# A change to a kernel

A Trainium2 kernel in raw Bass. Each change is traced through the code before it is run; then its result is given, and at the end why.

## The inputs

The reference program's inputs, by name, type and shape:

~~~text
x: float32 [8, 256, 128]
ctx_1024: float32 [8, 256, 128]
mask_B_ik0: int32 [8]
mask_BxS2_bk0: bool [8, 256]
L0_attn_q_w: float32 [128, 128]
L0_attn_k_w: float32 [128, 128]
L0_attn_v_w: float32 [128, 128]
L0_attn_o_w: float32 [128, 128]
L0_attn_q_b: float32 [128]
L0_attn_k_b: float32 [128]
L0_attn_v_b: float32 [128]
L0_attn_o_b: float32 [128]
L0_attn_ln_q_g: float32 [128]
L0_attn_ln_q_b: float32 [128]
L0_attn_ln_k_g: float32 [128]
L0_attn_ln_k_b: float32 [128]
L0_attn_ln_v_g: float32 [128]
L0_attn_ln_v_b: float32 [128]
L0_attn_beta_param: float32 [16]
L0_xattn_wq: float32 [128, 128]
L0_xattn_bq: float32 [128]
L0_xattn_wk: float32 [128, 128]
L0_xattn_bk: float32 [128]
L0_xattn_wv: float32 [128, 128]
L0_xattn_bv: float32 [128]
L0_xattn_wo: float32 [128, 128]
L0_xattn_bo: float32 [128]
L0_xattn_pos_bias: float32 [256, 256]
L0_xattn_gamma: float32 [128]
L0_xattn_beta: float32 [128]
L0_xattn_w1: float32 [128, 512]
L0_xattn_b1: float32 [512]
L0_xattn_w2: float32 [512, 128]
L0_xattn_b2: float32 [128]
L0_ffn_router_w: float32 [8, 128]
L0_ffn_rg: float32 [8, 128, 512]
L0_ffn_ru: float32 [8, 128, 512]
L0_ffn_rd: float32 [8, 512, 128]
L0_ffn_sg: float32 [128, 1024]
L0_ffn_su: float32 [128, 1024]
L0_ffn_sd: float32 [1024, 128]
L1_attn_q_w: float32 [128, 128]
L1_attn_k_w: float32 [128, 128]
L1_attn_v_w: float32 [128, 128]
L1_attn_conv_q_w: float32 [128, 4]
L1_attn_conv_k_w: float32 [128, 4]
L1_attn_conv_v_w: float32 [128, 4]
L1_attn_b_w: float32 [128, 8]
L1_attn_mix_w: float32 [128, 8]
L1_attn_mix_b: float32 [8]
L1_attn_mix_bias: float32 [8]
L1_attn_o_norm_w: float32 [16]
L1_attn_o_w: float32 [128, 128]
L1_xattn_w_q: float32 [1024, 128]
L1_xattn_b_q: float32 [1024]
L1_xattn_w_k: float32 [1024, 128]
L1_xattn_b_k: float32 [1024]
L1_xattn_w_v: float32 [1024, 128]
L1_xattn_b_v: float32 [1024]
L1_xattn_w_o: float32 [128, 1024]
L1_xattn_b_o: float32 [128]
L1_ffn_gate_w: float32 [8, 128]
L1_ffn_gate_b: float32 [8]
L1_ffn_w1: float32 [8, 128, 256]
L1_ffn_b1: float32 [8, 256]
L1_ffn_w2: float32 [8, 256, 128]
L1_ffn_b2: float32 [8, 128]
L2_attn_slope_rate: float32 [8, 1, 1]
L2_attn_qkvu_w: float32 [512, 128]
L2_attn_qkvu_b: float32 [512]
L2_attn_out_w: float32 [128, 128]
L2_attn_out_b: float32 [128]
L2_attn_theta: float32 [8, 1, 16]
L2_xattn_rms_scale: float32 [128]
L2_xattn_q_w: float32 [4, 128, 32]
L2_xattn_kv_w: float32 [2, 1, 128, 32]
L2_xattn_out_w: float32 [4, 32, 128]
L2_ffn_clip_x: float32 [1]
L2_ffn_clip_down: float32 [1]
L2_ffn_w_gate: float32 [352, 128]
L2_ffn_w_up: float32 [352, 128]
L2_ffn_w_down: float32 [128, 352]
L3_attn_Wq: float32 [128, 128]
L3_attn_bq: float32 [128]
L3_attn_Wk: float32 [128, 128]
L3_attn_bk: float32 [128]
L3_attn_Wv: float32 [128, 128]
L3_attn_bv: float32 [128]
L3_attn_Wo: float32 [128, 128]
L3_attn_bo: float32 [128]
L3_xattn_Wq: float32 [128, 128]
L3_xattn_bq: float32 [128]
L3_xattn_Wk: float32 [128, 128]
L3_xattn_bk: float32 [128]
L3_xattn_Wv: float32 [128, 128]
L3_xattn_bv: float32 [128]
L3_xattn_Wo: float32 [128, 128]
L3_xattn_bo: float32 [128]
L3_ffn_in_proj_w: float32 [384, 128]
L3_ffn_in_proj_b: float32 [384]
L3_ffn_out_proj_w: float32 [128, 128]
L3_ffn_out_proj_b: float32 [128]
L3_ffn_ln1_g: float32 [128]
L3_ffn_ln1_b: float32 [128]
L3_ffn_ln2_g: float32 [128]
L3_ffn_ln2_b: float32 [128]
L3_ffn_wg: float32 [128, 8]
L3_ffn_w1: float32 [8, 128, 512]
L3_ffn_b1: float32 [8, 512]
L3_ffn_w2: float32 [8, 512, 128]
L3_ffn_b2: float32 [8, 128]
~~~

## The kernel

This version passes the check below. Parts that the changes do not touch are left out, as marked.

~~~python
import numpy as np
import concourse.bass as bass
from concourse import mybir
F32 = mybir.dt.float32
BF16 = mybir.dt.bfloat16
I32 = mybir.dt.int32
U8 = mybir.dt.uint8
U32 = mybir.dt.uint32
ACT = mybir.ActivationFunctionType
ALU = mybir.AluOpType
AX = mybir.AxisListType
P = 128
B, S = 8, 256
N = B * S
CH = 512
# ... lines 16 to 23 left out
        self.sem = nc.alloc_semaphore(name)
# ... lines 25 to 31 left out
        self.eng, self.sem, self.n = eng, sem, 0
# ... lines 33 to 47 left out
class Core:
    SIGNALS = [
# ... lines 50 to 52 left out
        "qk_ready", "qk_taken", "v_ready", "v_taken", "out_added", "mixed_ready", "mixed_taken", "out_turned",
        "out_copied", "out_product", "aux_pe", "aux_v", "aux_s", "aux_p", "aux_pe2", "aux_v2", "aux_s2", "aux_pe3",
# ... lines 55 to 67 left out
    def __init__(self, nc, slots, packs):
# ... lines 69 to 89 left out
        self.psum = nc.alloc_psum_tensor("psum", [P, 8, CH], F32)
# ... lines 91 to 93 left out
        self.T = nc.alloc_sbuf_tensor("tiles", [P, 4, N], F32)
# ... lines 95 to 118 left out
        self.core, self.off = core, 0
# ... lines 120 to 149 left out
        srcs, ws, bias, res = waiting_output(c)
        project_stage(c, [(srcs, ws, bias, None, c.X, res)])
def norm_stage(c, src, dst, eps, centre=True, gain=None, shift=None, times=None, grow=1.0, before=None, add=None,
# ... lines 153 to 196 left out
    with nc.Block() as block:
        @block.tensor
        def _(pe):
# ... lines 200 to 240 left out
            def follow(i):
# ... lines 242 to 248 left out
                for j, job in enumerate(jobs):
# ... lines 250 to 254 left out
                    elif job_banks[s] == 5:
# ... lines 256 to 276 left out
        def _(dve):
# ... lines 278 to 319 left out
            for s, (i, j) in enumerate(steps):
# ... lines 321 to 325 left out
                elif by_vector[s]:
# ... lines 327 to 462 left out
    c.product_taken.advance(ns)
    c.product_taken_v.advance(nv)
def attention_stage(c, H, dh, q_src, k_src, v_src, wq, bq, wk, bk, wv, bv, wo, bo, scale=1.0,
                    head_scale=None, mask=None, prepare_mask=None, mask_words=0, shared_kv=False, top=0,
                    residual2=None, skip_max=False, still_values=False, causal=False, ready_qk=False):
    nc = c.nc
    nt = len(wq)
    per_tile = H // nt
    pitch = P // per_tile
    gpt = per_tile // 2
    NG = H // 2
    vg = P // (2 * dh)
    vw = dh if shared_kv else P
    U = 4
    rows = 32 if dh < 32 else dh
    TURN = 3
    MIX = 3 if skip_max else 4
    COPY = MIX + 1
    OUT = COPY + 1 if ready_qk else COPY
    SQ = max(8 // NG, 2)
    W = SQ * NG
    NIT = B // SQ
    VR = {1: 8, 2: 4}.get(vg, 2)
    ve = P if skip_max else dh
    nvh = vw // dh
    a = Arena(c)
    qb, kb = a.take(2, S), a.take(2, S)
    vsb = a.take(2, S)
    vb = a.take(VR, 2, nvh * ve)
    probs = None if skip_max else a.take(2, U, S)
    raw = a.take(2, U, S) if (mask or top) else None
    rest = a.take(2, U, S) if top else None
    turned = a.take(2, 2, 2, S)
    otok = a.take(2, 2, P)
    oT = a.take(2, S)
    rowmax, nbias = a.take(2, U), a.take(2, U)
    top8 = a.take(2, U, max(top // 8, 1), 8)
    sums, rest_sums, kept_sums, rsum = a.take(4, U), a.take(4, U), a.take(4, U), a.take(4, U)
    mb = a.take(mask_words) if mask_words else None
    gate = a.take(1)
    ident = c.w("identity")
    def bank(i):
        return c.psum[:, i, :]
    def pair(g):
        return c.psum[:, 2 * (g % 2):2 * (g % 2) + 2, :]
    def scores(g):
        return pair(g).rearrange("p a (q k) -> p (a q) k", k=S)
    def turn(head):
        return bank(4 + head).rearrange("p (n x) -> p n x", x=P)
    tiles = [(q, kt) for kt in range(2) for q in range(2) if not causal or q >= kt]
    turned_words = len(tiles) * P
# ... lines 514 to 519 stand in the diff
        place = c.psum[:, 7, S:2 * S] if ready_qk else c.psum[:, 6, :]
        return place[:, 0:2 * vw].rearrange("p (t v) -> p t v", t=2)
    def seen(u):
        return P if causal and u % 2 == 0 else S
    def turned_tiles(k, head):
        return turned[:, k % 2, head].rearrange("p t s -> p (t s)")[:, 0:turned_words]
    def starts_tile(g):
        return g % gpt == 0
    def starts_values(g):
        return g % (NG if shared_kv else vg) == 0
    def ends_output(g):
        return g % vg == vg - 1
    def sequence_rows(x, it, g, base, lo, n):
        return x[base:base + rows, bass.ds(seq_of(it, g) * S + lo, n)]
    def values(g):
        return vb[:, (g // (NG if shared_kv else vg)) % VR]
    per = {"q": W // gpt, "v": W // (NG if shared_kv else vg), "o": W // vg, "g": W, "b": SQ}
    def after(sig, kind, it, n):
        return sig.base + it * per[kind] + n + 1
    def queries_taken(it, g):
        return c.qk_taken.base + it * 2 * per["q"] + 2 * tile_n(g) + 2
    def mix_taken(it, g):
        if still_values:
            return c.out_copied, after(c.out_copied, "o", it, (g + 1) // vg - 1)
        return c.mixed_taken, after(c.mixed_taken, "g", it, g)
    TAIL = OUT + 1
    tile_n = lambda g: g // gpt
    val_n = lambda g: g // (NG if shared_kv else vg)
    out_n = lambda g: g // vg
    seq_of = lambda it, g: it * SQ + g // NG
    def engine(eng, step, chain=None):
        def steps(it, first, lo, hi):
            for t in range(lo, hi):
                step(it, t, lambda g: g < W and (g >= 0 or not first))
            if chain is not None:
                chain.clear()
        steps(0, True, 0, W)
        if ready_qk:
            for it in range(1, NIT):
                steps(it, False, 0, W)
        else:
            with eng.Fori(1, NIT) as it:
                steps(it, False, 0, W)
        steps(NIT - 1, False, W, W + TAIL)
    with nc.Block() as block:
        @block.gpsimd
        def _(pool):
            def step(it, t, ok):
                if t < W and t % NG == 0:
                    if ok(t - 2 * NG):
                        pool.wait_ge(c.v_ready.sem, after(c.v_ready, "v", it, val_n(t - NG) - 1))
                    sequence = v_src[:, bass.ds(seq_of(it, t) * S, S)]
                    nc.gpsimd.tensor_copy(vsb[:, (t // NG) % 2], sequence).then_inc(c.staged.sem, 1)
                g = t - 2
                if still_values and ok(g):
# ... lines 575 to 584 left out
                    nc.gpsimd.tensor_tensor(probs[:, g % 2], probs[:, g % 2], rest[:, g % 2], ALU.subtract) \
                        .then_inc(c.probs_picked.sem, 1)
            if residual2 is not None:
                nc.gpsimd.tensor_tensor(c.X[:, :], c.X[:, :], residual2[:, :], ALU.add).then_inc(c.aux_p.sem, 1)
            engine(pool, step)
        @block.tensor
        def _(pe):
            def make_values(it, g):
                if g % NG == 0:
                    pe.wait_ge(c.staged.sem, after(c.staged, "b", it, g // NG))
                lo = 0 if shared_kv else g % NG // vg * P
                for kt in range(2):
                    mm = nc.tensor.matmul(value_place(g)[:, kt, :], vsb[:, (g // NG) % 2, kt * P:(kt + 1) * P],
                                          wv[:, lo:lo + vw], start=True, stop=True)
                mm.then_inc(c.v_ready.sem, 1)
            def step(it, t, ok):
                g = t - 1
                if beside_scores and ok(t - 2):
                    pe.wait_ge(c.v_taken.sem, after(c.v_taken, "v", it, val_n(min(t, W + 1) - 2)))
                if ok(g):
                    if starts_tile(g) and not ready_qk:
                        pe.wait_ge(c.qk_taken.sem, queries_taken(it, g))
                    if ok(g - 2):
                        pe.wait_ge(c.probs_ready.sem, after(c.probs_ready, "g", it, g - 2))
                    hs = g % NG * 2
                    for u in range(U):
                        h = hs + u // 2
                        base = (h % per_tile) * pitch
                        half = slice((u % 2) * P, (u % 2 + 1) * P)
                        if ready_qk:
                            mm = nc.tensor.matmul(scores(g)[:, u, :], sequence_rows(q_src, it, g, base, half.start, P),
                                                  sequence_rows(k_src, it, g, base, 0, S), start=True, stop=True,
                                                  tile_position=(base, 0))
                            continue
                        q = qb[base:base + rows, tile_n(g) % 2, :]
                        k = kb[base:base + rows, tile_n(g) % 2, :]
                        lhs, rhs = (k[:, half], q) if skip_max else (q[:, half], k)
                        mm = nc.tensor.matmul(scores(g)[:, u, 0:seen(u)], lhs, rhs[:, 0:seen(u)], start=True, stop=True,
                                              tile_position=(base, 0))
                    mm.then_inc(c.scores_ready.sem, 1)
                g = t
                if g < W and beside_scores:
                    make_values(it, g)
                if g < W and starts_tile(g) and not ready_qk:
                    if ok(g - MIX - 1):
                        sig, count = mix_taken(it, g - MIX - 1)
                        pe.wait_ge(sig.sem, count)
                    if ok(g - 1) and ok(val_n(g - 1)) and not beside_scores:
                        pe.wait_ge(c.v_taken.sem, after(c.v_taken, "v", it, val_n(g - 1)))
                    i = g % NG // gpt
# ... lines 635 to 646 stand in the diff
                    for q, kt in tiles:
                        mm = nc.tensor.transpose(turn(head)[:, tiles.index((q, kt)), :],
                                                 probs[:, k3 % 2, 2 * head + q, kt * P:(kt + 1) * P], ident)
                    mm.then_inc(c.probs_turned.sem, 1)
                if turns:
                    ready = c.probs_picked if top or still_values else c.probs_ready
                    pe.wait_ge(ready.sem, after(ready, "g", it, k3))
                    if ok(k3 - 1):
                        pe.wait_ge(c.turned_copied_s.sem, after(c.turned_copied_s, "g", it, k3 - 1))
                    turn_head(0)
                if g < W and starts_values(g) and not beside_scores:
                    if not ready_qk:
                        pe.wait_ge(c.qk_taken.sem, queries_taken(it, g) - 1)
                    elif ok(g - NG):
                        pe.wait_ge(c.v_taken.sem, after(c.v_taken, "v", it, val_n(g - NG)))
# ... lines 662 to 669 stand in the diff
                    elif ok(o - vg):
                        pe.wait_ge(c.out_added.sem, after(c.out_added, "o", it, out_n(o) - 1))
                    pe.wait_ge(c.mixed_taken.sem, after(c.mixed_taken, "g", it, o))
                    for qt in range(2):
                        mm = nc.tensor.transpose(bank(7)[:, qt * P:(qt + 1) * P], otok[:, out_n(o) % 2, qt, :], ident)
                    mm.then_inc(c.out_turned.sem, 1)
                if turns:
                    if ok(k3 - 1):
                        pe.wait_ge(c.turned_copied.sem, after(c.turned_copied, "g", it, k3 - 1))
                    turn_head(1)
                m = t - MIX
                if ok(m):
                    if skip_max:
                        pe.wait_ge(c.probs_ready.sem, after(c.probs_ready, "g", it, m))
                    else:
                        pe.wait_ge(c.turned_copied.sem, after(c.turned_copied, "g", it, m))
                        pe.wait_ge(c.turned_copied_s.sem, after(c.turned_copied_s, "g", it, m))
                    if ready_qk:
                        pe.wait_ge(c.v_taken.sem, after(c.v_taken, "v", it, val_n(m)))
                        if m % vg == 0 and ok(m - 1):
                            pe.wait_ge(c.out_copied.sem, after(c.out_copied, "o", it, out_n(m - 1)))
                    elif g < W and starts_values(g) and not beside_scores:
                        pe.wait_ge(c.v_taken.sem, after(c.v_taken, "v", it, val_n(g)))
                    elif g < W and starts_tile(g):
                        pe.wait_ge(c.qk_taken.sem, queries_taken(it, g) - 1)
                    elif ok(m - 1):
                        sig, count = mix_taken(it, m - 1)
                        pe.wait_ge(sig.sem, count)
                    if beside_scores:
                        pe.wait_ge(c.v_taken.sem, after(c.v_taken, "v", it, val_n(m)))
                    v = values(m)
                    if still_values:
                        for kt in range(2):
                            for head in range(2):
                                at = (m % vg * 2 + head) * dh
                                lo = 0 if shared_kv else head * dh
                                q0 = P if causal and kt else 0
                                mm = nc.tensor.matmul(held[at:at + dh, q0:], v[:, kt, lo:lo + dh],
                                                      turned_tiles(m, head)[:, kt * S:kt * S + S - q0], start=(kt == 0),
                                                      stop=(kt == 1), tile_position=(0, at))
                    for u in range(0 if still_values else U):
                        lo = 0 if shared_kv else ((m % vg) * 2 + u // 2) * ve
                        for kt in range(2):
# ... lines 713 to 730 stand in the diff
        def _(act):
            def step(it, t, ok):
                o = t - COPY
                if still_values and ok(o) and ends_output(o):
                    act.wait_ge(c.mixed_ready.sem, after(c.mixed_ready, "g", it, o))
                    if ok(o - 2 * vg):
                        act.wait_ge(c.out_product.sem, after(c.out_product, "o", it, out_n(o) - 2))
                    nc.scalar.copy(oT[:, out_n(o) % 2, :], held).then_inc(c.out_copied.sem, 1)
                g = t
                if g < W and starts_tile(g) and not ready_qk:
                    i = g % NG // gpt
                    for n, (dst, b, src) in enumerate(((kb, bk, 6), (qb, bq, 7))):
                        act.wait_ge(c.qk_ready.sem, c.qk_ready.base + it * 2 * per["q"] + 2 * tile_n(g) + n + 1)
                        nc.scalar.activation(dst[:, tile_n(g) % 2, :], bank(src)[:, 0:S], ACT.Identity,
                                             bias=0.0 if b is None else b[:, i:i + 1]).then_inc(c.qk_taken.sem, 1)
                k = t - TURN
                if ok(k) and not skip_max:
                    act.wait_ge(c.probs_turned.sem, c.probs_turned.base + it * 2 * W + 2 * k + 1)
                    if ok(k - 2):
                        act.wait_ge(c.mixed_ready.sem, after(c.mixed_ready, "g", it, k - 2))
                    nc.scalar.copy(turned_tiles(k, 0), bank(4)[:, 0:turned_words]) \
                        .then_inc(c.turned_copied_s.sem, 1)
                o = t - OUT
                if ok(o) and ends_output(o) and not still_values:
                    act.wait_ge(c.out_turned.sem, after(c.out_turned, "o", it, out_n(o)))
                    nc.scalar.copy(oT[:, out_n(o) % 2, :], bank(7)[:, 0:S]).then_inc(c.out_copied.sem, 1)
                if ok(k) and top:
                    act.wait_ge(c.probs_turned.sem, c.probs_turned.base + it * 2 * W + 2 * k + 2)
                    nc.scalar.copy(turned[:, k % 2, 1].rearrange("p t s -> p (t s)"), bank(5)) \
                        .then_inc(c.turned_copied.sem, 1)
                g = t - 1
                if ok(g) and skip_max:
                    act.wait_ge(c.scores_ready.sem, after(c.scores_ready, "g", it, g))
                    if ok(g - 2):
                        act.wait_ge(c.mixed_ready.sem, after(c.mixed_ready, "g", it, g - 2))
                    for head in range(2):
                        h = g % NG * 2 + head
                        ins = nc.scalar.activation(turned[:, g % 2, head].rearrange("p t s -> p (t s)"),
                                                   pair(g)[:, head, :], ACT.Exp, scale=head_scale[:, h:h + 1])
                    ins.then_inc(c.probs_ready.sem, 1)
                elif ok(g):
                    act.wait_ge(c.scores_max.sem, after(c.scores_max, "g", it, g))
                    if ok(g - 2):
                        act.wait_ge(c.probs_turned.sem, c.probs_turned.base + it * 2 * W + 2 * (g - 1))
                    for u in range(U):
                        src = raw[:, g % 2, u, 0:seen(u)] if mask else scores(g)[:, u, :]
                        ins = nc.scalar.activation(probs[:, g % 2, u, 0:seen(u)], src, ACT.Exp,
                                                   bias=nbias[:, g % 2, u:u + 1], scale=scale,
                                                   accum_out=sums[:, g % 4, u:u + 1])
                        if top:
                            ins = nc.scalar.activation(rest[:, g % 2, u, :], raw[:, g % 2, u, :], ACT.Exp,
                                                       bias=nbias[:, g % 2, u:u + 1], scale=scale,
# ... lines 783 to 786 left out
        def _(dve):
            chain = Chain(dve, c.vector_chain)
            def maxima(it, g):
                s = g % 2
                dve.wait_ge(c.scores_ready.sem, after(c.scores_ready, "g", it, g))
                if beside_scores and g + 1 < W:
                    dve.wait_ge(c.v_ready.sem, after(c.v_ready, "v", it, val_n(g + 1)))
# ... lines 794 to 819 left out
            def step(it, t, ok):
                g = t - 1
                if ok(g):
                    if prepare_mask is not None and g % NG == 0:
                        prepare_mask(nc, dve, chain, seq_of(it, g), mb)
                    if not skip_max:
                        maxima(it, g)
                g = t
                if g < W and starts_values(g):
                    dve.wait_ge(c.v_ready.sem, after(c.v_ready, "v", it, val_n(g)))
                    dst = values(g).rearrange("p t (h e) -> p t h e", e=ve)[:, :, :, 0:dh]
                    src = value_place(g).rearrange("p t (h e) -> p t h e", e=dh)
                    if bv is None:
                        ins = nc.vector.tensor_copy(dst, src)
                    else:
                        lo = g % NG // vg * P
                        b = bv[:, lo:lo + vw].rearrange("p (h e) -> p h e", e=dh).unsqueeze(1)
                        ins = nc.vector.tensor_tensor(dst, src, b.broadcast_to([P, 2, nvh, dh]), ALU.add)
                    ins.then_inc(c.v_taken.sem, 1)
                k = t - 2
                if ok(k) and still_values:
                    dve.wait_ge(c.probs_ready.sem, after(c.probs_ready, "g", it, k))
                    nc.vector.reciprocal(rsum[:, k % 4, :], sums[:, k % 4, :]).then_inc(c.sums_inverted.sem, 1)
                k = t - TURN
                if ok(k) and still_values:
                    dve.wait_ge(c.probs_turned.sem, c.probs_turned.base + it * 2 * W + 2 * k + 2)
                    if ok(k - 2):
                        dve.wait_ge(c.mixed_ready.sem, after(c.mixed_ready, "g", it, k - 2))
                    nc.vector.tensor_copy(turned_tiles(k, 1), bank(5)[:, 0:turned_words]) \
                        .then_inc(c.turned_copied.sem, 1)
                elif ok(k) and not skip_max:
                    dve.wait_ge(c.probs_ready.sem, after(c.probs_ready, "g", it, k))
                    total = sums[:, k % 4, :]
                    if top:
                        chain.link(nc.vector.tensor_tensor(kept_sums[:, k % 4, :], total, rest_sums[:, k % 4, :],
                                                           ALU.subtract))
                        total = kept_sums[:, k % 4, :]
                    chain.step(nc.vector.reciprocal(rsum[:, k % 4, :], total))
                    if not top:
                        dve.wait_ge(c.probs_turned.sem, c.probs_turned.base + it * 2 * W + 2 * k + 2)
                        if ok(k - 2):
                            dve.wait_ge(c.mixed_ready.sem, after(c.mixed_ready, "g", it, k - 2))
                        nc.vector.tensor_copy(turned[:, k % 2, 1].rearrange("p t s -> p (t s)"), bank(5)) \
                            .then_inc(c.turned_copied.sem, 1)
                m = t - MIX
                if ok(m) and not still_values:
                    dve.wait_ge(c.mixed_ready.sem, after(c.mixed_ready, "g", it, m))
                    if skip_max:
                        chain.link(nc.vector.reciprocal(rsum[:, m % 4, :].unsqueeze(2), mixed[:, :, dh:dh + 1]))
                    lo = m % vg * 2 * dh
                    dst = otok[:, out_n(m) % 2, :, lo:lo + 2 * dh].rearrange("p q (h d) -> p h q d", d=dh)
                    inv = rsum[:, m % 4, :].rearrange("p (h q) -> p h q", q=2).unsqueeze(3)
                    nc.vector.tensor_tensor(dst, mixed.rearrange("p (h q) d -> p h q d", q=2)[:, :, :, 0:dh],
                                            inv.broadcast_to([P, 2, 2, dh]), ALU.mult) \
                        .then_inc(c.mixed_taken.sem, 1)
                o = t - OUT
                if ok(o) and ends_output(o):
# ... lines 877 to 883 stand in the diff
            if residual2 is not None:
                dve.wait_ge(c.aux_p.sem, c.aux_p.at(1))
            engine(dve, step, chain)
    c.aux_p.advance(int(residual2 is not None))
    groups, outs = B * NG, B * NG // vg
    tiles_taken = 0 if ready_qk else 2 * groups // gpt
    for s, n in ((c.staged, B), (c.qk_ready, tiles_taken), (c.qk_taken, tiles_taken),
                 (c.v_ready, B * per["v"] // SQ), (c.v_taken, B * per["v"] // SQ), (c.scores_ready, groups),
                 (c.scores_max, 0 if skip_max else groups), (c.probs_ready, groups),
                 (c.probs_picked, groups if top or still_values else 0),
                 (c.sums_inverted, groups if still_values else 0), (c.probs_turned, 0 if skip_max else 2 * groups),
                 (c.turned_copied, 0 if skip_max else groups), (c.turned_copied_s, 0 if skip_max else groups),
                 (c.mixed_ready, groups), (c.mixed_taken, 0 if still_values else groups),
                 (c.out_turned, 0 if still_values else outs), (c.out_copied, outs),
                 (c.out_product, outs), (c.out_added, outs)):
        s.advance(n)
def clear_buffers(c):
    nc = c.nc
    zeros = c.T[:, 1, :]
    _, values = banded_heads_buffers(c)
    with nc.Block() as block:
        @block.gpsimd
        def _(pool):
            nc.gpsimd.memset(zeros, 0.0).then_inc(c.zeros_made.sem, 1)
        @block.vector
        def _(dve):
            nc.vector.memset(values, 0.0).then_inc(c.aux_v.sem, 1)
            dve.wait_ge(c.aux_v.sem, c.aux_v.at(1))
            nc.vector.memset(values.rearrange("p b t h e -> p (b t h) e")[:, :, 8:9], 1.0)
        @block.sync
        def _(sp):
            sp.wait_ge(c.zeros_made.sem, c.zeros_made.at(1))
            for j in range(2):
                rows = c.choice_rows[j * N:(j + 1) * N, :].rearrange("(p r) x -> p (r x)", p=P)
                sp.dma_start(rows, zeros).then_inc(c.slots_cleared.sem, 16)
    c.zeros_made.advance(1)
    c.aux_v.advance(1)
    c.slots_cleared.advance(32)
def banded_heads_buffers(c):
    top = c.work_words
    banded = c.work[:, top - 4 * N:top].rearrange("p (t x) -> p t x", x=N)
    values = c.work[:, top - 5 * N:top - 4 * N].rearrange("p (b t h e) -> p b t h e", b=2, t=2, e=32)
    return banded, values
def layer0_attention(c):
    nc = c.nc
    start_loads(c, [pack_load(c, c.big_loaded, "L0"), pack_load(c, c.loaded_ahead, "L0f", c.packs["L0"])])
    n2 = c.T[:, 3, :]
    norm_stage(c, c.X, n2, "eps55", grow=1.0 + 1e-5, also=(c.HN, "eps5"))
    loads_done(c, c.slots_cleared)
    loads_done(c, c.big_loaded)
    banded, values = banded_heads_buffers(c)
# ... lines 935 to 939 left out
    otok, oT = a.take(2, 2, P), a.take(2, S)
# ... lines 941 to 949 left out
    wq, wk, wv, wo, bo = (c.w("L0a_" + s) for s in ("wq", "wk", "wv", "wo", "bo"))
# ... lines 951 to 958 left out
    with nc.Block() as block:
# ... lines 960 to 969 left out
        def _(pe):
# ... lines 971 to 1018 left out
            def new_values(b):
                if b >= 2:
                    pe.wait_ge(c.out_added.sem, c.out_added.at(b - 1))
                if b == 0:
                    pe.wait_ge(c.rows_normed.sem, c.rows_normed.at(2 * NC))
                if b == 1:
                    pe.wait_ge(c.v_taken.sem, c.v_taken.at(1))
# ... lines 1026 to 1029 left out
            def mix(s):
                b, tg = s // TG, s % TG
                pe.wait_ge(c.probs_ready.sem, c.probs_ready.at(2 * s + 2))
                if tg == 0:
                    pe.wait_ge(c.v_taken.sem, c.v_taken.at(b + 1))
# ... lines 1035 to 1045 left out
            def pick(b):
                pe.wait_ge(c.mixed_taken.sem, c.mixed_taken.at(TG * (b + 1)))
                pe.wait_ge(c.v_taken.sem, c.v_taken.at(min(b + 2, B)))
# ... lines 1049 to 1059 left out
            def project(b):
                pe.wait_ge(c.out_copied.sem, c.out_copied.at(b + 1))
                nc.tensor.matmul(c.psum[:, 7, 0:S], wo, oT[:, b % 2, :], start=True, stop=True) \
                    .then_inc(c.out_product.sem, 1)
# ... lines 1064 to 1104 left out
        def _(dve):
# ... lines 1106 to 1136 left out
            def take_values(b):
# ... lines 1138 to 1140 left out
                v.tensor_tensor(values[:, b % 2, :, :, 0:8],
                                c.psum[:, 7, 0:S].rearrange("p (t h e) -> p t h e", t=2, e=8),
                                bias_v.rearrange("p (h e) -> p h e", e=8).unsqueeze(1).broadcast_to([P, 2, 16, 8]),
                                ALU.add).then_inc(c.v_taken.sem, 1)
            for s in range(STEPS + 4):
# ... lines 1146 to 1164 left out
                if tg == 2:
                    dve.wait_ge(c.out_turned.sem, c.out_turned.at(b))
                    v.tensor_copy(oT[:, (b - 1) % 2, :], c.psum[:, 7, 0:S]).then_inc(c.out_copied.sem, 1)
                if tg == 3:
                    dve.wait_ge(c.out_product.sem, c.out_product.at(b))
                    x = c.X[:, (b - 1) * S:b * S]
                    v.scalar_tensor_tensor(x, c.psum[:, 7, 0:S], bo, x, ALU.add, ALU.add).then_inc(c.out_added.sem, 1)
            chain.clear()
    for s, n in ((c.rows_normed, 2 * NC), (c.scores_ready, 2 * STEPS), (c.banded_by_scalar, TG),
# ... lines 1174 to 1176 left out
                 (c.v_ready, B), (c.v_taken, B), (c.mixed_ready, STEPS), (c.mixed_taken, STEPS), (c.heads_picked, B),
                 (c.heads_scaled, B), (c.out_turned, B), (c.out_copied, B), (c.out_product, B), (c.out_added, B),
# ... lines 1179 to 1329 left out
def route_stage(c, bias, w_b, a, mode, capacity=None, w_t=None):
# ... lines 1331 to 1333 left out
    before = a.take(NT, E)
# ... lines 1335 to 1438 left out
def expert_stage(c, src, experts, w_b, a, out_bias=None, w_t=None):
# ... lines 1440 to 1455 left out
    with nc.Block() as block:
# ... lines 1457 to 1460 left out
        def _(pe):
            with pe.Fori(0, NC) as i:
# ... lines 1463 to 1490 left out
                if out_bias is not None:
                    pe.wait_ge(c.aux_p.sem, c.aux_p.at(NC))
                    pe.wait_ge(c.out_added.sem, c.out_added.base + i)
# ... lines 1494 to 1514 left out
        def _(dve):
            chain = Chain(dve, c.vector_chain)
            with dve.Fori(0, NC) as i:
# ... lines 1518 to 1550 left out
                xs = c.X[:, bass.ds(i * CH, CH)]
                chain.link(nc.vector.tensor_tensor(xs, xs, acc, ALU.add))
                chain.clear()
                if out_bias is not None:
                    dve.wait_ge(c.product_ready.sem, c.product_ready.base + i + 1)
                    nc.vector.tensor_tensor(xs, xs, c.psum[:, 7, :], ALU.add).then_inc(c.out_added.sem, 1)
# ... lines 1557 to 1561 left out
    if out_bias is not None:
        c.product_ready.advance(NC)
        c.out_added.advance(NC)
def layer0_experts(c):
    nc = c.nc
    CAP = int(1.25 * N / E)
    SLOTS = E * CAP
    GROUPS = -(-CAP // P)
    HIGH = GROUPS * E
# ... lines 1571 to 1579 left out
    xs, xe = a.take(HIGH, P), a.take(SLOTS)
# ... lines 1581 to 1603 left out
    spare = xs.rearrange("p s x -> p (s x)")
# ... lines 1605 to 1636 left out
    with nc.Block() as block:
# ... lines 1638 to 1648 left out
        def _(pool):
            def fetch(e):
                for k, (_, size) in enumerate(M):
                    h = GROUPS * e + k
                    nc.gpsimd.indirect_dma_start(xs[0:size, h, :], None, c.token_rows,
# ... lines 1654 to 1677 left out
        def _(pe):
# ... lines 1679 to 1698 left out
            def turn_slots(e):
# ... lines 1700 to 1702 left out
                for k, (lo, size) in enumerate(M):
                    mm = nc.tensor.transpose(c.psum[:, 6 + e % 2, lo:lo + size], xs[0:size, GROUPS * e + k, :],
# ... lines 1705 to 1944 left out
    def bank(n):
        return c.psum[:, n, :].rearrange("p (k x) -> p k x", x=P)
# ... lines 1947 to 2060 left out
    def bank(n):
        return c.psum[:, n, :].rearrange("p (k x) -> p k x", x=P)
# ... lines 2063 to 2268 left out
def delta_outputs(c, k, q_odd, q_even, U, padded, masks, probs, oT, inv_q, gates, vt, o_t, squares, sums):
    nc = c.nc
    H, D = 8, 16
# ... lines 2272 to 2288 left out
    with nc.Block() as block:
        @block.tensor
        def _(pe):
# ... lines 2292 to 2315 left out
            def mix(n):
# ... lines 2317 to 2322 left out
                if e == 0 and b >= 2:
                    pe.wait_ge(c.out_copied.sem, c.out_copied.at(b - 1))
# ... lines 2325 to 2331 left out
            def turn(b):
                pe.wait_ge(c.out_copied.sem, c.out_copied.at(b + 1))
                if b >= 1:
                    pe.wait_ge(c.heads_scaled.sem, c.heads_scaled.at(b))
                for t in range(2):
                    mm = nc.tensor.transpose(turned[:, t, :], oT[:, b % 2, t * P:(t + 1) * P], ident)
# ... lines 2338 to 2351 left out
        def _(act):
# ... lines 2353 to 2360 left out
            for b in range(B + 2):
                if b < B:
# ... lines 2363 to 2365 left out
                    nc.scalar.copy(oT[:, b % 2, :], mixed(b)).then_inc(c.out_copied.sem, 1)
# ... lines 2367 to 2405 left out
    for s, n in ((c.updates_moved, 4), (c.updates_placed, 4), (c.scores_ready, 2 * len(units)),
                 (c.scores_masked, 2 * len(units)),
                 (c.mixed_ready, len(units)), (c.out_copied, B), (c.out_turned, B), (c.heads_scaled, B), (c.gated, B),
                 (c.squared, B), (c.norms_summed, B)):
        s.advance(n)
def delta_finish(c, o_t, sums, inv, o_f, weighted):
    nc = c.nc
    H, D = 8, 16
# ... lines 2414 to 2416 left out
    bank = [c.psum[:, j, :].rearrange("p (g t r s) -> p g t r s", g=2, t=2, s=32) for j in range(4)]
# ... lines 2418 to 2472 left out
def conv_tokens(c, q, k, v, taps, kt, vt, gates, lengths, inv, sizes):
    nc = c.nc
    H = 8
# ... lines 2476 to 2488 left out
    def bank(n):
        return c.psum[:, n % 6, :].rearrange("p (k x) -> p k x", x=P)
# ... lines 2491 to 2498 left out
    with nc.Block() as block:
# ... lines 2500 to 2533 left out
        def _(dve):
            chain = Chain(dve, c.vector_chain)
            vec = nc.vector
            def convolve(n):
                x, w, y = tensors[n], taps[n], acc[n]
                K = w.shape[1]
                xs = x.rearrange("p (b s) -> p b s", s=S)
                ys = y.rearrange("p (b s) -> p b s", s=S)
                chain.link(vec.tensor_scalar(y, x, w[:, K - 1:K], None, ALU.mult))
                for back in range(1, K):
                    ins = vec.scalar_tensor_tensor(ys[:, :, back:], xs[:, :, 0:S - back], w[:, K - 1 - back:K - back],
# ... lines 2545 to 2608 left out
def layer1_attention(c):
# ... lines 2610 to 2629 left out
    oT = words(at + 3328, 2, S)
# ... lines 2631 to 2643 left out
    delta_scan(c, kt, w_f, values, state, kept, base, known, U, q, q_even, oT[:, 0, :])
    sums = lengths[:, 0:P]
    delta_outputs(c, k, q, q_even, U, padded, masks, probs, oT, inv[:, P:2 * P], gates, vt, kt,
# ... lines 2647 to 2649 left out
def layer1_cross(c):
# ... lines 2651 to 2653 left out
    wq, wk, wo = c.w("L1x_wq"), c.w("L1x_wk"), c.w("L1x_wo")
# ... lines 2655 to 2659 left out
    attention_stage(c, 16, 64, c.HN, c.CT, c.T[:, 3, :], [wq[:, t, :] for t in range(8)], c.w("L1x_bq"),
                    [wk[:, t, :] for t in range(8)], c.w("L1x_bk"), c.w("L1x_wv"), c.w("L1x_bv"),
                    [wo[:, t, :] for t in range(8)], c.w("L1x_bo"), scale=1.0 / 8.0,
                    mask=lambda mb, qt: mb[:, qt * S:(qt + 1) * S], prepare_mask=prepare, mask_words=3 * S,
                    still_values=True, causal=True)
# ... lines 2665 to 2673 left out
def rotary_projection(c, jobs, trig, scratch, decay, factor):
    nc = c.nc
    H, D = 8, 16
# ... lines 2677 to 2749 left out
def layer2_attention(c):
    nc = c.nc
    H, D = 8, 16
# ... lines 2753 to 2790 left out
    with nc.Block() as block:
        @block.tensor
        def _(pe):
# ... lines 2794 to 2819 left out
            def make_states(b):
                pe.wait_ge(c.v_taken.sem, c.v_taken.at(b + 1))
# ... lines 2822 to 2827 left out
            def mix(b):
                pe.wait_ge(c.scores_masked.sem, c.scores_masked.at(2 * b + 2))
                pe.wait_ge(c.states_scaled.sem, c.states_scaled.at(b + 1))
                if b >= 2:
                    pe.wait_ge(c.out_copied.sem, c.out_copied.at(b - 1))
# ... lines 2833 to 2856 left out
        def _(act):
# ... lines 2858 to 2863 left out
            for b in range(B):
# ... lines 2865 to 2867 left out
                nc.scalar.copy(q0[:, b * S:(b + 1) * S], out(b)).then_inc(c.out_copied.sem, 1)
        @block.vector
        def _(dve):
            v = nc.vector
            def take_values(b):
# ... lines 2873 to 2878 left out
                ins.then_inc(c.v_taken.sem, 1)
# ... lines 2880 to 2909 left out
    for s, n in ((c.rotated, B), (c.scores_ready, 2 * B), (c.scores_masked, 2 * B), (c.keys_turned, B), (c.keys_kept, B),
                 (c.v_ready, B), (c.v_taken, B), (c.states_made, B), (c.states_scaled, B), (c.mixed_ready, B),
                 (c.out_copied, B), (c.zeros_made, 1)):
# ... lines 2913 to 2917 left out
def layer2_cross(c):
# ... lines 2919 to 2940 left out
    attention_stage(c, 4, 32, q, k, c.T[:, 3, :], [ident], None, [ident], None,
                    c.w("L2x_wv"), None, [c.w("L2x_wo")], None, scale=float(32 ** -0.5),
                    mask=lambda mb, qt: mb, prepare_mask=prepare, mask_words=S, shared_kv=True, still_values=True, ready_qk=True)
# ... lines 2944 to 2985 left out
def layer2_mlp(c):
# ... lines 2987 to 3002 left out
    amax, xs, part, warm = a.take(4), a.take(4), a.take(3, CH), a.take(1)
# ... lines 3004 to 3018 left out
    with nc.Block() as block:
        @block.tensor
        def _(pe):
# ... lines 3022 to 3044 left out
            def down(i):
# ... lines 3046 to 3049 left out
                mm.then_inc(c.out_product.sem, 1)
# ... lines 3051 to 3112 left out
        def _(dve):
# ... lines 3114 to 3120 left out
            def add_output(i):
                dve.wait_ge(c.out_product.sem, c.out_product.at(i + 1))
# ... lines 3123 to 3127 left out
            chain.link(v.tensor_tensor(xs[:, 1:2], amax[:, 1:2], sigm[:, 0:1], ALU.mult))
            chain.link(v.tensor_scalar(xs[:, 0:1], xs[:, 1:2], float(1.0 / 127.0), None, ALU.mult))
            chain.link(v.reciprocal(xs[:, 1:2], xs[:, 0:1]))
            for i in range(NC):
                chain.link(v.tensor_scalar(tmp[:, ch[i]], c.HN[:, ch[i]], xs[:, 1:2], MAGIC, ALU.mult, ALU.add))
                v.tensor_scalar(tmp[:, ch[i]], tmp[:, ch[i]], MAGIC + 127.0, MAGIC - 128.0, ALU.min, ALU.max) \
                    .then_inc(c.rows_ready.sem, 1)
                if i == 0:
                    v.tensor_scalar(ws[:, 0:6], ws[:, 0:6], xs[:, 0:1], None, ALU.mult).then_inc(c.scales_ready.sem, 1)
# ... lines 3137 to 3148 left out
            chain.link(v.tensor_tensor(xs[:, 2:3], amax[:, 3:4], sigm[:, 1:2], ALU.mult))
            chain.link(v.tensor_scalar(xs[:, 3:4], xs[:, 2:3], float(1.0 / 127.0), None, ALU.mult))
            chain.link(v.reciprocal(xs[:, 2:3], xs[:, 3:4]))
            chain.link(v.tensor_scalar(ws[:, 7:8], ws[:, 6:7], xs[:, 3:4], None, ALU.mult))
            for i in range(NC):
                for t in range(3):
                    h = hidden[t][0:rows[t], ch[i]]
                    chain.link(v.tensor_scalar(h, h, xs[0:rows[t], 2:3], MAGIC, ALU.mult, ALU.add))
# ... lines 3157 to 3161 left out
    for s, n in ((c.rows_ready, NC), (c.rows_copied, NC), (c.scales_ready, 1), (c.gate_ready, NU),
                 (c.gates_ready, NU), (c.hidden_by_vector, NU), (c.tokens_kept_v, NU), (c.tokens_kept_s, NU),
                 (c.out_product, NC), (c.scores_max, 2), (c.keep_ready, 2), (c.softened, 1), (c.copied, 1),
                 (c.columns_turned, 1), (c.columns_kept_s, 1), (c.experts_joined, 2), (c.biases_placed, 1), (c.zeros_made, 1)):
        s.advance(n)
def topk_attention(c):
    nc = c.nc
    H, D, K, U = 16, 8, 32, 4
    SCALE = float(D ** -0.5)
    NG, GROUPS, TILES = H // 2, B * H // 2, B * H // 4
# ... lines 3172 to 3177 left out
    update = a.take(2, S)
# ... lines 3179 to 3184 left out
    wq, bq, wk, bk, wo = (c.w(f"L3a_{n}") for n in ("wq", "bq", "wk", "bk", "wo"))
    def bank(i):
        return c.psum[:, i, :]
# ... lines 3188 to 3200 left out
    with nc.Block() as block:
        @block.tensor
        def _(pe):
            def project(tile):
# ... lines 3205 to 3207 left out
                if tile:
                    pe.wait_ge(c.qk_taken.sem, c.qk_taken.at(tile))
# ... lines 3210 to 3214 left out
            def score(n):
                tile = n // 2
                if n % 2 == 0:
                    pe.wait_ge(c.qk_taken.sem, c.qk_taken.at(tile + 1))
# ... lines 3219 to 3226 left out
            def make_values(n):
                if n == 3:
                    pe.wait_ge(c.v_taken.sem, c.v_taken.at(1))
# ... lines 3230 to 3234 left out
            def mix(n):
                b, tile = n // NG, n // 2
# ... lines 3237 to 3239 left out
                if n == 0:
                    pe.wait_ge(c.v_taken.sem, c.v_taken.at(4))
                if n % 2 == 0 and tile >= 1:
                    pe.wait_ge(c.out_copied.sem, c.out_copied.at(tile))
                for kt in range(2):
                    for head in range(2):
                        at, lo = (n % 2 * 2 + head) * 32, (n % NG * 2 + head) * D
# ... lines 3247 to 3250 left out
            def put_out(b, lo, hi):
                pe.wait_ge(c.out_copied.sem, c.out_copied.at(4 * b + hi))
                pe.wait_ge(c.qk_taken.sem, c.qk_taken.at(min(4 * b + 7, TILES)))
                for j in range(lo, hi):
                    mm = nc.tensor.matmul(bank(7)[:, 0:S], wo[:, j, :], attended[:, b % 2, j, :], start=(j == 0),
                                          stop=(j == 3))
                if hi == 4:
                    mm.then_inc(c.out_product.sem, 1)
            def turn(n):
                pe.wait_ge(c.probs_picked.sem, c.probs_picked.at(n + 1))
                if n == 0:
                    pe.wait_ge(c.v_taken.sem, c.v_taken.at(4))
# ... lines 3263 to 3274 left out
            def project_context(n, t):
                pe.wait_ge(c.qk_taken.sem, c.qk_taken.at(t // 2 + 2))
                if t > 10:
                    pe.wait_ge(c.outputs_kept.sem, c.outputs_kept.at((t - 11) // NG + 1))
# ... lines 3279 to 3291 left out
            for t in range(GROUPS + 3):
# ... lines 3293 to 3300 left out
                if t >= 10 and (t - 10) % NG == 0:
                    put_out((t - 10) // NG, 3 if t == GROUPS + 2 else 0, 4)
# ... lines 3303 to 3309 left out
        def _(act):
            ch = Chain(act, c.scalar_chain)
            def take_queries(tile):
# ... lines 3313 to 3316 left out
                nc.scalar.activation(qb[:, tile % 2, :], bank(7)[:, S:2 * S], ACT.Identity,
                                     bias=bq[:, tile % 4:tile % 4 + 1]).then_inc(c.qk_taken.sem, 1)
# ... lines 3319 to 3343 left out
            def take_heads(tile):
                b = tile // 4
                act.wait_ge(c.mixed_ready.sem, c.mixed_ready.at(2 * tile + 2))
                if b >= 2 and tile % 4 == 0:
                    act.wait_ge(c.out_product.sem, c.out_product.at(b - 1))
                nc.scalar.copy(attended[:, b % 2, tile % 4, :], held(tile)).then_inc(c.out_copied.sem, 1)
            def take_output(b):
                act.wait_ge(c.out_product.sem, c.out_product.at(b + 1))
                if b >= 2:
                    act.wait_ge(c.out_added.sem, c.out_added.at(b - 1))
# ... lines 3354 to 3360 left out
            for t in range(GROUPS + 4):
# ... lines 3362 to 3371 left out
                if t >= 10 and (t - 10) % NG == 0 and t < GROUPS + 2:
                    take_output((t - 10) // NG)
# ... lines 3374 to 3377 left out
        def _(dve):
# ... lines 3379 to 3392 left out
            def take_values(n):
                dve.wait_ge(c.v_ready.sem, c.v_ready.at(n + 1))
                dst = values[:, 4 * n:4 * n + 4, :]
                v.tensor_tensor(dst, value_bank(n).rearrange("p (t f) -> p t f", f=P),
                                c.w("L3a_bv").unsqueeze(1).broadcast_to([P, 4, P]), ALU.add).then_inc(c.v_taken.sem, 1)
            for n in range(GROUPS):
# ... lines 3399 to 3410 left out
                if n == 0:
                    for i in range(3):
                        take_values(i)
                    dve.wait_ge(c.v_taken.sem, c.v_taken.at(3))
# ... lines 3415 to 3417 left out
                if n % NG == NG - 1:
# ... lines 3419 to 3435 left out
            dve.wait_ge(c.out_product.sem, c.out_product.at(B))
# ... lines 3437 to 3440 left out
        def _(pool):
# ... lines 3442 to 3450 left out
            def add(b):
                pool.wait_ge(c.outputs_kept.sem, c.outputs_kept.at(b + 1))
                seq = sequence(b)
                g.tensor_tensor(c.X[:, seq], c.X[:, seq], update[:, b % 2, :], ALU.add).then_inc(c.out_added.sem, 1)
# ... lines 3455 to 3463 left out
            for t in range(GROUPS + 3):
# ... lines 3465 to 3468 left out
                if t >= 11 and (t - 11) % NG == 0:
                    add((t - 11) // NG)
            ch.clear()
    for s, n in ((c.qk_ready, TILES), (c.qk_taken, TILES), (c.scores_ready, GROUPS), (c.v_ready, 4), (c.v_taken, 4),
                 (c.turned_copied, GROUPS), (c.mixed_ready, GROUPS), (c.out_copied, TILES), (c.out_product, B),
                 (c.probs_turned, GROUPS + 1), (c.scores_max, GROUPS), (c.kept_summed, GROUPS),
                 (c.probs_ready, GROUPS + U - 1), (c.outputs_kept, B - 1), (c.sums_inverted, GROUPS),
                 (c.probs_picked, GROUPS + 1), (c.out_added, B - 1), (c.turned_copied_s, 1),
# ... lines 3477 to 3481 left out
def layer3_cross(c):
    nc = c.nc
    H, D = 16, 8
# ... lines 3485 to 3488 left out
    SLOTS = 3
# ... lines 3490 to 3592 left out
def position_attention(c, q, k, v, w, bias, wo, bo, scale):
# ... lines 3594 to 3623 left out
    with nc.Block() as block:
        @block.tensor
        def _(pe):
# ... lines 3627 to 3651 left out
            def mix(l):
# ... lines 3653 to 3655 left out
                for i in range(4):
                    mm = nc.tensor.matmul(mixed(l), wo, folded[:, l % 2, i * S:(i + 1) * S], start=(i == 0), stop=(i == 3))
# ... lines 3658 to 3759 left out
    w, bias = c.w("L3f_win"), c.w("L3f_bin")
# ... lines 3761 to 3766 left out
    both, b_row = joined_experts(c)
# ... lines 3768 to 3849 left out
def lay_out(a):
# ... lines 3851 to 3906 left out
    nothing = np.zeros(8, np.float32)
# ... lines 3908 to 3921 left out
    after = np.arange(S)[None, :] > np.arange(S)[:, None]
# ... lines 3923 to 3937 left out
    w, bias = a["L2_attn_qkvu_w"].reshape(4, P, P), a["L2_attn_qkvu_b"].reshape(4, P)
# ... lines 3939 to 3977 left out
    for sub, name in (("a", "attn"), ("x", "xattn")):
        L.add("L3", f"L3{sub}_wv", a[f"L3_{name}_Wv"].T)
        L.add("L3", f"L3{sub}_bv", everywhere(a[f"L3_{name}_bv"]))
        wo = a[f"L3_{name}_Wo"].T
        L.add("L3", f"L3{sub}_wo", padded_heads(wo.T).transpose(2, 1, 0) if sub == "a" else wo)
# ... lines 3983 to 4045 left out
~~~

## The check

Each version is built for the chip and then run in the instruction-level simulator with its race detector on. The run must end, and the outputs must be finite and agree with the reference within bounds. A version can fail by a data race, a semaphore race, a deadlock, NaN or inf, wrong values, a read of memory that it has not written, or a refusal by the build. The simulator fills memory that was never written with NaN and refuses most reads of bytes that still belong to an earlier tile.

## Change 1, to the kernel above

~~~diff
--- before.py
+++ after.py
@@ -514,6 +514,7 @@
     mixed = None if still_values else c.psum[:, 6, 0:U * ve].rearrange("p (u d) -> p u d", d=ve)
     held = c.psum[:, 6, S:2 * S]
     beside_scores = causal and still_values
+    output = c.psum[:, 7, S:2 * S] if beside_scores else c.psum[:, 7, 0:S]
     def value_place(g):
         if beside_scores:
             return c.psum[:, 2 * ((g - 1) % 2):2 * ((g - 1) % 2) + 2, P:P + vw]
@@ -635,12 +636,20 @@
                     src = bass.ds(seq_of(it, g) * S, S)
                     nc.tensor.matmul(bank(6)[:, 0:S], wk[i], k_src[:, src], start=True, stop=True) \
                         .then_inc(c.qk_ready.sem, 1)
-                    if ok(g - OUT - 1):
+                    if ok(g - OUT - 1) and not beside_scores:
                         pe.wait_ge(c.out_added.sem, after(c.out_added, "o", it, (g - OUT) // vg - 1))
                     if ok(g - gpt):
                         pe.wait_ge(c.qk_taken.sem, queries_taken(it, g - gpt))
                     nc.tensor.matmul(bank(7)[:, 0:S], wq[i], q_src[:, src], start=True, stop=True) \
                         .then_inc(c.qk_ready.sem, 1)
+                o = t - OUT
+                out = ok(o) and ends_output(o)
+                if out and beside_scores:
+                    pe.wait_ge(c.out_copied.sem, after(c.out_copied, "o", it, out_n(o)))
+                    if ok(o - vg):
+                        pe.wait_ge(c.out_added.sem, after(c.out_added, "o", it, out_n(o) - 1))
+                    nc.tensor.matmul(output, wo[o % NG // vg], oT[:, out_n(o) % 2, :],
+                                     start=True, stop=True).then_inc(c.out_product.sem, 1)
                 k3 = t - TURN
                 turns = ok(k3) and not skip_max
                 def turn_head(head):
@@ -662,8 +671,6 @@
                         if ok(g - OUT - 1):
                             pe.wait_ge(c.out_added.sem, after(c.out_added, "o", it, out_n(g - OUT - 1)))
                     make_values(it, g)
-                o = t - OUT
-                out = ok(o) and ends_output(o)
                 if out and not still_values:
                     if g < W and starts_tile(g):
                         pe.wait_ge(c.qk_taken.sem, queries_taken(it, g))
@@ -713,18 +720,14 @@
                             mm = nc.tensor.matmul(mixed[:, u, :], turned[:, m % 2, u // 2, kt, (u % 2) * P:(u % 2 + 1) * P],
                                                   v[:, kt, lo:lo + ve], start=(kt == 0), stop=(kt == 1))
                     mm.then_inc(c.mixed_ready.sem, 1)
-                if out:
+                if out and not beside_scores:
                     pe.wait_ge(c.out_copied.sem, after(c.out_copied, "o", it, out_n(o)))
                     if still_values:
                         if ready_qk:
                             pe.wait_ge(c.v_taken.sem, after(c.v_taken, "v", it, val_n(min(g, W - 1))))
                             if ok(o - vg):
                                 pe.wait_ge(c.out_added.sem, after(c.out_added, "o", it, out_n(o) - 1))
-                        elif g < W and starts_tile(g):
-                            pe.wait_ge(c.qk_taken.sem, queries_taken(it, g))
-                        elif ok(o - vg):
-                            pe.wait_ge(c.out_added.sem, after(c.out_added, "o", it, out_n(o) - 1))
-                    nc.tensor.matmul(bank(7)[:, 0:S], wo[o % NG // vg], oT[:, out_n(o) % 2, :],
+                    nc.tensor.matmul(output, wo[o % NG // vg], oT[:, out_n(o) % 2, :],
                                      start=True, stop=True).then_inc(c.out_product.sem, 1)
             engine(pe, step)
         @block.scalar
@@ -877,7 +880,7 @@
                     dve.wait_ge(c.out_product.sem, after(c.out_product, "o", it, out_n(o)))
                     xs = c.X[:, bass.ds(seq_of(it, o) * S, S)]
                     bias = 0.0 if bo is None or o % NG >= vg else bo
-                    nc.vector.scalar_tensor_tensor(xs, bank(7)[:, 0:S], bias, xs, ALU.add, ALU.add) \
+                    nc.vector.scalar_tensor_tensor(xs, output, bias, xs, ALU.add, ALU.add) \
                         .then_inc(c.out_added.sem, 1)
             if skip_max:
                 chain.link(nc.vector.memset(vb, 1.0))
~~~

### Trace

1. The diff, hunk by hunk.
   - Hunk 1 adds `output`: bank 7, words S:2S when `beside_scores`, else bank 7, words 0:S.
   - Hunk 2 drops the `out_added` wait before the query matmul when `beside_scores`. It computes `o`, `out` earlier and, for `beside_scores`, issues the output product directly after the query matmul, behind waits on `out_copied` and `out_added`.
   - Hunk 3 removes the old place where `o`, `out` were set.
   - Hunk 4 limits the late output product to `not beside_scores`, removes its branches on `qk_taken` and `out_added`, and writes `output`.
   - Hunk 5 makes the vector add read `output`.

2. Constants of the affected stage. `layer1_cross` passes H=16, dh=64, eight weight tiles, `still_values=True, causal=True`. So per_tile=2, gpt=1, NG=8, vg=1, MIX=4, COPY=OUT=5, SQ=2, W=16, NIT=4, TAIL=6. Every g starts a tile and values, and every o ends an output. The other printed call, `layer2_cross`, has causal False and ready_qk True, so `output` stays `bank(7)[:, 0:S]` and its branch with `v_taken` and `out_added` is kept. Its order does not change. The removed elif branches served only still_values without ready_qk, which among the printed calls is `layer1_cross`. Any other calls would be in the left-out lines.

3. Names and indices. `o = t - OUT` and `out` are set before `turn_head` and before all three uses, and nothing printed in the PE step reassigns them. At it=1, t=0, o=-5 gives `out_n(o) % 2` = 1 and `wo[o % NG // vg]` = wo[3]. The scalar copy for the same o also uses slot 1. The count is base+16-5+1 = base+12, the right one for output 11 of the first trip. In the tail, t=16..20 gives o=11..15 and t=21 gives o=16, for which ok fails. All 16 outputs of the last trip are issued.

4. Can the earlier wait deadlock? At t=8, o=3, PE waits `out_copied` for o=3. The scalar copy of o=3 is first in its step 8 and waits `mixed_ready` for 3, which PE issued in step 7 (m=3). PE already waits for the same count through `mix_taken(it, g - MIX - 1)` = `mix_taken(it, 3)`. The `out_added` wait asks for output 2, which the vector queue adds at the end of its step 7. From PE, that step needs `scores_ready` 6, `v_ready` 7, `probs_turned` for k=4, `mixed_ready` 2 and `out_product` 2, all issued by PE up to step 7; it also waits `probs_ready` 5, a scalar increment of step 6. There is no cycle.

5. Data in `oT`. The product for o=3 reads slot 1 after `out_copied` 3. The scalar copy of o=5 into that slot waits `out_product` for o-2=3. The move keeps this closed.

6. Same words of the output half. The product for o=3 writes bank 7, S:2S, after `out_added` for o=2, so the vector read of the previous output is finished. Exact-address reuse of the output half is ordered. The query half is also ordered against itself: PE waits `queries_taken(it, g - gpt)` before writing query g.

7. Now the two halves against each other, since both lie in bank 7 on all 128 partitions. The Trainium skill's PSUM page says two engines touching one bank and quadrant at once raise a collision even at disjoint columns, with reads possibly wrong. Moving to words S:2S therefore does not separate the accesses.

8. PE product against scalar query read, t=8. PE issues `nc.tensor.matmul(bank(7)[:, 0:S], wq[i], ...)` with `qk_ready` reaching base+18. The scalar queue waits exactly that (`2 * tile_n(g) + n + 1` = 16+1+1 = 18) and then reads `bank(src)[:, 0:S]` with src=7. Next on PE comes the product for o=3, writing bank 7, S:2S. Does any wait put the product behind the scalar read?
   - `out_copied` for o=3: incremented by the scalar copy at the head of its step 8, before the query activation on that queue. It says nothing about the read.
   - `out_added` for o=2: the vector work of step 7. It does not depend on query 8.
   - `queries_taken(it, 7)`: the previous query only.

   The wait that covered this was `pe.wait_ge(c.qk_taken.sem, queries_taken(it, g))` in the removed elif, and the new block has no counterpart. Before the first output, at t=0..4 of the first trip, `ok(o)` is false. From t=5 on (o=0) the pair is open each step while t<16 in the first and last calls, and at every t of the loop trips. Query matmul completion releases the scalar read at the moment the product is next on PE, so overlap is the ordinary schedule.

9. PE query matmul against vector output read. At t=8 the product for o=3 is issued and the vector queue later reads `output` for o=3 at the end of its step 8. At t=9 PE writes the query half again. The old wait there was `(g - OUT) // vg - 1` = 3, the `out_added` of just that output; now it is skipped by `and not beside_scores`. What remains before the query matmul of step 9 includes:
   - v_taken for t-2=7, a vector increment of step 7;
   - `queries_taken` 8 and `out_copied` 4, scalar increments;
   - `probs_ready` for 6;
   - in step 8, `turned_copied` for k3-1=4 and m=4, vector increments of step 7.

   None follows the vector add of step 8. A late chain is also checked: `out_copied` 4 needs `mixed_ready` 4, a PE instruction of step 8, with no vector work of step 8 behind it. This is a second unordered pair in bank 7. The scalar read of query 9 is likewise unordered with that vector read, and the page counts two reads as a collision.

10. Is the rule honoured by unchanged lines with disjoint words? In bank 6, keys are in 0:S and `held` in S:2S. Before mixing into `held`, PE waits `queries_taken(it, g) - 1`, the key taken. The vector queue waits `v_ready` for g+1 before reading scores beside which values are written. Both waits guard words that do not overlap. They help close bank 6 and banks 0..3, and bank 7 has lost its equivalent.

11. Accumulate bits. Query and output matmuls each run with start=True, stop=True as single matmuls, so clearing the bank's bits loses no partial sum. Operands stay legal: [128,256] fp32 at word 256 of bank 7 is within 2 KiB, and the vector add has one PSUM input, `output`, with xs in SBUF.

12. Weighing. Indices, slots, counts and progress close. The first fault met is at t=5 of the first trip: the PE write of output 0 in bank 7 with no order against the scalar read of query 5 in the same bank and quadrants. The query matmul against the vector read of the preceding output follows a step later. Both are missing orderings on every schedule, although actual overlap depends on timing. The forecast is a PSUM bank conflict reported as a race. The remaining doubt is whether a checker looks only at overlapping words.

Verdict before the run: it fails with a data race (chance of passing: 9 in 100).

### Result

The version failed with a data race.

~~~text
PsumBankConflict: PSUM bank conflict (core 0): Activation READ(psum) and the earlier PE WRITE(psum) both use PSUM bank 7, partitions 0-31, and nothing orders them: the earlier instruction is PE instruction #2636 and engine Activation is only synchronized with PE instructions through #2635.
Prior Instruction I-7446 :  PE Matmult wait:S[out_copied]>=17 out=[dt.float32@psum_set+3840:[[4096, 128], [1, 256]]] in=[dt.float32@work_set+10240:[[16896, 128], [1, 256]], dt.float32@big_weights_set+6235:[[15598, 128], [1, 128]]] start_tensor_calc=True stop_tensor_calc=True tile_size=(128, 128) tile_position=(0, 0)  update:S[out_product]++1
Current Instruction I-8647 : ACT Activation wait:S[qk_ready]>=12 out=[dt.float32@work_set+256:[[16896, 128], [1, 256]]] in=[dt.float32@psum_set+3584:[[4096, 128], [1, 256]], dt.float32@big_weights_set+3152:[[15598, 128], [1, 1]], 1, 0] func=ActivationFunctionType.Identity  update:S[qk_taken]++1
~~~

## Trying a fix

Step 8 found this. PE's write at 3840 is bank 7, word 256; Activation's read at 3584 is word 0. `qk_ready` 12 is query 5 if its base is 0. The product needs `queries_taken`; step 9's pair needs `out_added` back. The removed branches elsewhere return too.

~~~diff
--- before.py
+++ after.py
@@ -637,5 +637,5 @@
                     nc.tensor.matmul(bank(6)[:, 0:S], wk[i], k_src[:, src], start=True, stop=True) \
                         .then_inc(c.qk_ready.sem, 1)
-                    if ok(g - OUT - 1) and not beside_scores:
+                    if ok(g - OUT - 1):
                         pe.wait_ge(c.out_added.sem, after(c.out_added, "o", it, (g - OUT) // vg - 1))
                     if ok(g - gpt):
@@ -646,4 +646,6 @@
                 out = ok(o) and ends_output(o)
                 if out and beside_scores:
+                    if g < W and starts_tile(g):
+                        pe.wait_ge(c.qk_taken.sem, queries_taken(it, g))
                     pe.wait_ge(c.out_copied.sem, after(c.out_copied, "o", it, out_n(o)))
                     if ok(o - vg):
@@ -728,4 +730,8 @@
                             if ok(o - vg):
                                 pe.wait_ge(c.out_added.sem, after(c.out_added, "o", it, out_n(o) - 1))
+                        elif g < W and starts_tile(g):
+                            pe.wait_ge(c.qk_taken.sem, queries_taken(it, g))
+                        elif ok(o - vg):
+                            pe.wait_ge(c.out_added.sem, after(c.out_added, "o", it, out_n(o) - 1))
                     nc.tensor.matmul(output, wo[o % NG // vg], oT[:, out_n(o) % 2, :],
                                      start=True, stop=True).then_inc(c.out_product.sem, 1)
~~~

Bank 7 now passes in one chain: query matmul, scalar read, early product, vector read, next query matmul. The scalar copy behind the new wait needs only PE work already issued: `mixed_ready` of step t-1 and both matmuls of step t, so no cycle appears. The tail has no queries and keeps `out_added`. The product stays ahead of the transposes. The remaining risk is an ordering in left-out lines that leaned on the late product. Chance of passing: 90 in 100.

The patched version passed the check.

The run confirms that the restored `out_added` wait and the new `qk_taken` wait together cure the race (not run on a chip); no run tested either alone. They give up the query matmul's freedom from `out_added`. The two branches in the late block serve no printed call and guess at left-out ones. "needs only PE work already issued" is false: the scalar queue first passes its step t-1, which waits for the vector's `scores_max`.

## Why change 1 failed

The deciding rule is the message's bank × 32-partition conflict, and the Trainium skill's PSUM page agrees: two engines on disjoint words of one bank and quadrant still collide. Before the change, the removed `elif` on `qk_taken` and the `out_added` wait before the query matmul kept the accesses apart.

A chip would be harmed where the two overlap in time: the page reports error 1004 and wrong data for a TensorE write against a ScalarE read.

The trace in hindsight. The forecast was right. Step 8 decided it: it named the exact pair, the removed `qk_taken` wait and, with step 12, t=5 of the first trip.

Step 8 has one false aside: "while t<16 in the first and last calls". The last call runs t=16..21 and issues no query; the pair is open at t=5..15 of the first call and at every t of the loop trips.

Step 9's "with no vector work of step 8 behind it" holds for `mixed_ready` 4 but not for `out_copied` 4. The scalar queue makes that copy in its step 9, after its step 8 has waited for `scores_max` 7, which belongs to the vector's `maxima` at the head of step 8. That work comes before the vector add of step 8, so the pair is still unordered.

The second fault, in step 9 (query matmul and query read against the vector read of the previous output), follows from the code, but no run showed it: the message stops at the first. The patched version lacks it, because `out_added` is waited for before the query matmul again. The result settles step 12's doubt: the checker compares banks, since these words are disjoint.

To carry over. When a matmul into a shared PSUM bank is moved, in time or to other words of that bank, or loses a wait, check that every other engine's access to the bank in the same 32-partition quadrants, read or write, is still ordered before or after it. A count incremented before that access on the other engine's queue does not show that the access is done.
